# A change to a kernel

A Trainium2 kernel in raw Bass. Each change is traced through the code before it is run; then its result is given, and at the end why.

## The inputs

From the reference program:

~~~python
kernel_name = 'mk_gnn_resnorm_d4_gnn_r32_7d5563'
~~~

The reference program's inputs, by name, type and shape:

~~~text
x: float32 [128, 512]
src: int32 [4096]
dst: int32 [4096]
edge_attr_64: float32 [4096, 64]
L0_gnn_Wq: float32 [512, 512]
L0_gnn_bq: float32 [512]
L0_gnn_Wk: float32 [512, 512]
L0_gnn_bk: float32 [512]
L0_gnn_Wv: float32 [512, 512]
L0_gnn_bv: float32 [512]
L0_gnn_Wo: float32 [512, 512]
L0_gnn_bo: float32 [512]
L0_gnn_W1: float32 [512, 1024]
L0_gnn_b1: float32 [1024]
L0_gnn_W2: float32 [1024, 512]
L0_gnn_b2: float32 [512]
L0_gnn_g1: float32 [512]
L0_gnn_be1: float32 [512]
L0_gnn_g2: float32 [512]
L0_gnn_be2: float32 [512]
L1_gnn_W1: float32 [1088, 512]
L1_gnn_b1: float32 [512]
L1_gnn_W2: float32 [512, 512]
L1_gnn_b2: float32 [512]
L1_gnn_W3: float32 [1024, 512]
L1_gnn_b3: float32 [512]
L1_gnn_W4: float32 [512, 512]
L1_gnn_b4: float32 [512]
L1_gnn_gamma: float32 [512]
L1_gnn_beta: float32 [512]
L2_gnn_W1: float32 [512, 128]
L2_gnn_b1: float32 [128]
L2_gnn_W2: float32 [128, 512]
L2_gnn_b2: float32 [512]
L3_gnn_W_self: float32 [512, 512]
L3_gnn_W_neigh: float32 [512, 512]
L3_gnn_bias: float32 [512]
L3_gnn_gamma: float32 [512]
L3_gnn_beta: float32 [512]
~~~

## The kernel

This version passes the check below. Parts that the changes do not touch are left out, as marked.

~~~python
import concourse.bass as bass
from concourse import mybir
from contextlib import ExitStack
F32 = mybir.dt.float32
F32R = mybir.dt.float32r
BF16 = mybir.dt.bfloat16
I32 = mybir.dt.int32
ALU = mybir.AluOpType
ACT = mybir.ActivationFunctionType
AX = mybir.AxisListType
P = 128
N = 128
D = 512
KC = D // P
E = 4096
ET = E // P
EDIM = 64
HEADS = 8
HEAD = D // HEADS
FF = 2 * D
FC = FF // P
HID2 = 128
EPS = 1e-5
GT = 4
GE = GT * P
G = E // GE
LAG2 = 2
LAG3 = 4
HALF = KC * GE
TINY = 2.0 ** -63
ROWS = ["L0_gnn_bv", "L0_gnn_bo", "L0_gnn_g1", "L0_gnn_be1", "L0_gnn_b2", "L0_gnn_g2", "L0_gnn_be2",
        "L1_gnn_b2", "L1_gnn_b4", "L1_gnn_gamma", "L1_gnn_beta", "L2_gnn_b2",
        "L3_gnn_bias", "L3_gnn_gamma", "L3_gnn_beta"]
COLS = [("L0_gnn_bq", KC), ("L0_gnn_bk", KC), ("L0_gnn_b1", FC), ("L1_gnn_b1", KC), ("L1_gnn_b3", KC)]
def gnn_kernel(nc, a, out):
    ctx = ExitStack()
    with ctx:
        def sb(name, shape, dt=F32):
            return ctx.enter_context(nc.sbuf_tensor(name, shape, dt))
        def sem(name):
            return ctx.enter_context(nc.semaphore(name))
        Z = sb("Z", [P, 2, 2 * HALF])
        T = sb("T", [P, 2 * HALF])
        Dg = sb("Dg", [P, GT, N], F32R)
# ... lines 45 to 50 left out
        xs = sb("xs", [P, D])
        xT = sb("xT", [P, KC, N])
        xw = sb("xw", [P, D])
        y = sb("y", [P, D])
        iota_row = sb("iota_row", [P, P])
        iota_col = sb("iota_col", [P, 1])
        ident = sb("ident", [P, P])
        dcol = sb("dcol", [P, ET], I32)
# ... lines 59 to 68 left out
        tiny = sb("tiny", [P, 1])
        small_n = sb("small_n", [P, 2, N])
        Z0, Z1 = Z[:, 0, :], Z[:, 1, :]
        def chunks(v, k):
            return v.rearrange("p (c n) -> p c n", c=k)
        def stage(*tensors):
            with ExitStack() as st:
                made = []
                for name, words, dt in tensors:
                    t = st.enter_context(nc.sbuf_tensor(name, [P, words], dt))
                    made.append(t[:, :])
            return [t for t, (name, _, _) in zip(made, tensors) if not name.startswith("pad")]
        W = KC * D
# ... lines 82 to 84 left out
        Hhi, Hlo, Mhi, Mlo, W2hi, W2lo, Ahi, Alo, Bhi, Blo, ST, DT, EAT = stage(
            ("Hhi", 2 * W, F32R),
            ("Hlo", 2 * W, F32R),
            ("Mhi", W, F32R), ("Mlo", W, F32R),
            ("W2hi", W, F32R), ("W2lo", W, F32R),
            ("Ahi", D, F32R), ("Alo", D, F32R), ("Bhi", D, F32R), ("Blo", D, F32R),
            ("ST", E, F32R), ("DT", E, F32R),
            ("EAT", E, F32R))
        WsT, WnT, tail, WsR, WnR, W4, G1, G2, W3 = stage(
            ("WsT", W, F32), ("WnT", W, F32), ("tail", 2 * W, F32), ("pad1", 5 * W, F32),
            ("WsR", W, F32), ("WnR", W, F32), ("W4", W, F32), ("G1", D, F32), ("G2", D, F32),
            ("pad2", 2 * D, F32), ("W3", 2 * W, F32))
        stage_bytes = ctx.enter_context(nc.sbuf_tensor("stages", [P, 15 * W], F32))
        Wq, Wk, Wv, Wo, W4, WsR, WnR, WsT, WnT, G1 = (chunks(w, KC) for w in (Wq, Wk, Wv, Wo, W4, WsR, WnR, WsT, WnT, G1))
        W2hi, W2lo = chunks(W2hi, KC), chunks(W2lo, KC)
        W3 = chunks(W3, 2 * KC)
        Hhi, Hlo = (h.rearrange("p (a k n) -> p a k n", a=2, k=KC) for h in (Hhi, Hlo))
        Mhi, Mlo = chunks(Mhi, GT), chunks(Mlo, GT)
# ... lines 103 to 115 left out
        ffT = chunks(MB[:, 2 * D:4 * D], FC)
        xb = MA[:, D:2 * D]
        xb_late = tail[:, 7 * D:8 * D]
        Wc_raw = y
        idrow = [idrow0[0:1, :], T[0:1, :].bitcast(I32)]
        rowvec8 = chunks(rowvec8[0:1, :], 8)
        rowvec = sb("rowvec", [1, 2, D])
        ux = tail[:, 0:D]
        zu = tail[:, D:2 * D]
        tu = tail[:, 2 * D:3 * D]
        uT = chunks(tail[:, 3 * D:4 * D], KC)
        aggT = chunks(tail[:, 4 * D:5 * D], KC)
        agg_sb = tail[:, 5 * D:6 * D]
        r1g = tail[:, 6 * D + HID2:6 * D + 2 * HID2]
        p1g = tail[:, 6 * D + 2 * HID2:6 * D + 3 * HID2]
        nmT = chunks(tail[:, 7 * D:8 * D], KC)
        bank = [ctx.enter_context(nc.psum_tensor(f"bank{i}", [P, D], F32)) for i in range(8)]
        AGG, ST1, ST2 = bank[0], [bank[1], bank[2], bank[7]], bank[3:7]
        def quarter(b, j):
            return b[:, P * j:P * (j + 1)]
        col = {}
        at = 0
# ... lines 138 to 143 left out
        S = {}
        for name in ("x_in ids_in vecs_in ea_in wq_in wk_in wv_in wo_in f1_in f2_in w1ab_in wc_in w2_in w3_in w4_in g_in ws_in wn_in b1g_in "
                     "out_stored consts ident_ready x_transposed xT_ready cols_done cols_ready q_done k_done v_done "
                     "qk_ready v_ready onehot_bf ct_done ct_read scores_done scores_read s_centred exp_done attn_ready ao_done ao_ready wo_done "
                     "stat_ready rstd_ready nx_ready nT_done nT_ready f1_done ff_ready f2_done "
                     "ids_row bc_ready st_ready ea_hi ea_split ea_T ea_Tready w2_hi w2_split c_split ab_done ab_ready "
                     "graphT_ready graphT_done graph_ready deg_ready dinv_ready "
                     "z1_done z1_read z2_done z2_read sig1 sig2 log1 log2 tanh1 tanh2 h_mul h_hi h_lo m_mul m_hi m_lo m_lo_last m_oh agg_done st1_all "
                     "ux_done ux_ready agg_ready aggT_done aggT_ready u_done zu_ready u_act u_ready o_done "
                     "g0_done g0_ready g1_done g1_ready g2_done g2_ready g3_done nm_done nm_ready l3_done wt_done wt_ready y_final "
                     "dve_chain act_chain pool_chain").split():
            S[name] = sem(name)
        row_in = [sem(f"row_in{i}") for i in range(10)]
        row_out = sem("row_out")
        block = ctx.enter_context(nc.Block())
        def w_view(w):
            return w.rearrange("(c p) n -> p c n", p=P)
        def hop(eng, name):
            n = [0]
            def link(ins):
                n[0] += 1
                ins.then_inc(S[name], 1)
                eng.wait_ge(S[name], n[0])
            return link
        def z1(g):
            return chunks(Z[:, g % 2, 0:HALF], KC)
        def z2(g):
            return chunks(Z[:, g % 2, HALF:], GT)
        def units(g, j=0):
            return KC * g + j + (KC if g else 0)
        T1, T2 = chunks(T[:, 0:HALF], KC), chunks(T[:, HALF:], GT)
        @block.sync
        def _(sp):
            sp.dma_start(xs[:, :], a["x"]).then_inc(S["x_in"], 16)
            sp.dma_start(dcol[:, :], a["dst"].rearrange("(p t) -> p t", p=P)).then_inc(S["ids_in"], 16)
            sp.dma_start(Wq, w_view(a["L0_gnn_Wq"])).then_inc(S["wq_in"], 16)
            sp.wait_ge(S["vecs_in"], 16 * len(COLS))
            sp.dma_start(Wk, w_view(a["L0_gnn_Wk"])).then_inc(S["wk_in"], 16)
            sp.dma_start(ea_raw, a["edge_attr_64"].rearrange("(p t) n -> p t n", p=P)).then_inc(S["ea_in"], 16)
            sp.dma_start(Wv, w_view(a["L0_gnn_Wv"])).then_inc(S["wv_in"], 16)
            sp.dma_start(Wo, w_view(a["L0_gnn_Wo"])).then_inc(S["wo_in"], 16)
            sp.wait_ge(S["bc_ready"], 2)
            sp.dma_start(F1, w_view(a["L0_gnn_W1"])).then_inc(S["f1_in"], 16)
            sp.wait_ge(S["st_ready"], 2)
            sp.dma_start(W1ab, w_view(a["L1_gnn_W1"][0:2 * D, :])).then_inc(S["w1ab_in"], 16)
            sp.wait_ge(S["ea_split"], 1)
            sp.dma_start(W2raw, w_view(a["L1_gnn_W2"])).then_inc(S["w2_in"], 16)
            sp.wait_ge(S["ea_T"], 8)
            sp.dma_start(F2, w_view(a["L0_gnn_W2"])).then_inc(S["f2_in"], 16)
            for i in range(8, 15):
                if i >= 10:
                    sp.wait_ge(row_out, i - 1)
                sp.dma_start(rowvec[0:1, i % 2, :], a[ROWS[i]].rearrange("(o n) -> o n", o=1)).then_inc(row_in[8 + i % 2], 16)
            sp.wait_ge(S["z1_done"], units(G))
            sp.dma_start(W3, w_view(a["L1_gnn_W3"])).then_inc(S["w3_in"], 16)
            sp.dma_start(W4, w_view(a["L1_gnn_W4"])).then_inc(S["w4_in"], 16)
            sp.dma_start(G1, w_view(a["L2_gnn_W1"])).then_inc(S["g_in"], 16)
            sp.dma_start(G2, a["L2_gnn_W2"]).then_inc(S["g_in"], 16)
            sp.dma_start(WsR, w_view(a["L3_gnn_W_self"])).then_inc(S["ws_in"], 16)
            sp.dma_start(WnR, w_view(a["L3_gnn_W_neigh"])).then_inc(S["wn_in"], 16)
            sp.wait_ge(S["y_final"], 1)
            sp.dma_start(out, y[:, :]).then_inc(S["out_stored"], 16)
            sp.wait_ge(S["out_stored"], 16)
        @block.gpsimd
        def _(pool):
            chain = hop(pool, "pool_chain")
            pool.iota(iota_row[:, :], pattern=[[1, P]], base=0, channel_multiplier=0,
                      allow_small_or_imprecise_dtypes=True).then_inc(S["consts"], 1)
            pool.iota(iota_col[:, :], pattern=[[0, 1]], base=0, channel_multiplier=1,
                      allow_small_or_imprecise_dtypes=True).then_inc(S["consts"], 1)
            pool.memset(mhalf[:, :], -0.5).then_inc(S["consts"], 1)
            pool.wait_ge(S["consts"], 3)
            def row(i):
                if i < 8:
                    pool.wait_ge(row_in[i], 16)
                    src = rowvec8[:, i, :]
                else:
                    pool.wait_ge(row_in[8 + i % 2], 16 * (i // 2 - 3))
                    src = rowvec[0:1, i % 2, :]
                pool.partition_broadcast(rows[:, slot[ROWS[i]], :], src).then_inc(row_out, 1)
            def inverse_root(k, src, dst, ready, signal):
                pool.wait_ge(ready, k)
                pool.tensor_tensor(dst, src, mhalf[:, :], ALU.pow).then_inc(signal, 1)
            norms = [0]
            def norm():
                norms[0] += 1
                inverse_root(norms[0], mv[:, 1:2], rstd[:, :], S["stat_ready"], S["rstd_ready"])
            pool.wait_ge(S["ids_row"], 32)
            pool.partition_broadcast(src_bc, idrow[0]).then_inc(S["bc_ready"], 1)
            pool.partition_broadcast(dst_bc, idrow[1]).then_inc(S["bc_ready"], 1)
            row(0)
            pool.wait_ge(S["ea_hi"], 1)
            pool.tensor_tensor(EAs[:, :, EDIM:], ea_raw, EAs[:, :, 0:EDIM], ALU.subtract).then_inc(S["ea_split"], 1)
            for i in range(1, 8):
                row(i)
            inverse_root(1, small[:, 1:2], small[:, 2:3], S["deg_ready"], S["dinv_ready"])
            norm()
            pool.wait_ge(S["w2_hi"], 1)
            pool.tensor_tensor(W2lo[:, :, :], W2raw, W2hi.bitcast(F32), ALU.subtract).then_inc(S["w2_split"], 1)
            norm()
            norm()
            pool.wait_ge(S["nx_ready"], 3)
            for i in range(8, 15):
                row(i)
            def low(dst, z, high, signal):
                pool.tensor_tensor(dst, z, high.bitcast(F32), ALU.subtract).then_inc(signal, 1)
            for s in range(G + LAG2):
                if 1 <= s < G:
                    for h in range(2):
                        pool.wait_ge(S["h_hi"], 2 * s + h + 1)
                        e = slice(GE // 2 * h, GE // 2 * (h + 1))
                        low(Hlo[:, s % 2, :, e], z1(s)[:, :, e], Hhi[:, s % 2, :, e], S["h_lo"])
                if s >= LAG2:
                    g = s - LAG2
                    for h in range(1 if g == G - 1 else 2):
                        pool.wait_ge(S["m_hi"], 2 * g + h + 1)
                        t = slice(GT // 2 * h, GT // 2 * (h + 1))
                        low(Mlo[:, t, :], z2(g)[:, t, :], Mhi[:, t, :], S["m_lo"])
            for _ in range(5):
                norm()
        @block.scalar
        def _(act):
            act.dma_start(scol[:, :], a["src"].rearrange("(p t) -> p t", p=P)).then_inc(S["ids_in"], 16)
            act.dma_start(idrow[1], a["dst"].rearrange("(o n) -> o n", o=1)).then_inc(S["ids_row"], 16)
            act.dma_start(idrow[0], a["src"].rearrange("(o n) -> o n", o=1)).then_inc(S["ids_row"], 16)
            for name, k in COLS:
# ... lines 270 to 275 left out
            def bias_out(dst, src, name, j, func=ACT.Identity):
                return act.activation(dst, src, func, bias=cols[:, col[name] + j:col[name] + j + 1])
# ... lines 278 to 300 left out
            act.wait_ge(S["w2_in"], 16)
            act.activation(W2hi[:, :, :], W2raw, ACT.Copy).then_inc(S["w2_hi"], 1)
            def mish(g1, g2):
                t2 = T1 if g2 == G - 1 else T2
                if g1 is not None:
                    act.wait_ge(S["z1_read"], units(g1 + 1))
                    if g1 >= 1:
                        act.wait_ge(S["h_mul"], 2 * g1)
                    act.activation(T1, z1(g1), ACT.Sigmoid, scale=-1.0).then_inc(S["sig1"], 1)
                if g2 is not None:
                    for h in range(2):
                        act.wait_ge(S["z2_read"], GT * g2 + 2 * (h + 1))
                        if g2 == G - 1:
                            act.wait_ge(S["h_mul"], 2 * G)
                        elif g2 >= 1:
                            act.wait_ge(S["m_mul"], 2 * g2)
                        t = slice(2 * h, 2 * (h + 1))
                        act.activation(t2[:, t, :], z2(g2)[:, t, :], ACT.Sigmoid, scale=-1.0).then_inc(S["sig2"], 1)
                if g1 is not None:
                    act.wait_ge(S["sig1"], g1 + 2)
                    act.activation(T1, T1, ACT.Ln, bias=tiny[:, 0:1]).then_inc(S["log1"], 1)
                if g2 is not None:
                    act.wait_ge(S["sig2"], 2 * (g2 + 1))
                    act.activation(t2, t2, ACT.Ln, bias=tiny[:, 0:1]).then_inc(S["log2"], 1)
                act.preload_act_table_set("sigmoid_and_others")
                if g1 is not None:
                    act.wait_ge(S["log1"], g1 + 2)
                    for h in range(2):
                        e = slice(GE // 2 * h, GE // 2 * (h + 1))
                        act.activation(T1[:, :, e], T1[:, :, e], ACT.Tanh, scale=-1.0).then_inc(S["tanh1"], 1)
                if g2 is not None:
                    act.wait_ge(S["log2"], g2 + 1)
                    for h in range(2):
                        t = slice(2 * h, 2 * (h + 1))
                        act.activation(t2[:, t, :], t2[:, t, :], ACT.Tanh, scale=-1.0).then_inc(S["tanh2"], 1)
            for h in range(2):
                e = slice(GE // 2 * h, GE // 2 * (h + 1))
                act.wait_ge(S["z1_read"], KC * (h + 1))
                act.activation(T1[:, :, e], z1(0)[:, :, e], ACT.Sigmoid, scale=-1.0).then_inc(S["sig1"], 1)
                act.wait_ge(S["sig1"], h + 1)
                act.activation(T1[:, :, e], T1[:, :, e], ACT.Ln, bias=tiny[:, 0:1]).then_inc(S["log1"], 1)
                act.preload_act_table_set("sigmoid_and_others")
                act.wait_ge(S["log1"], h + 1)
                act.activation(T1[:, :, e], T1[:, :, e], ACT.Tanh, scale=-1.0).then_inc(S["tanh1"], 1)
            for g in range(1, G - 1):
                mish(g, g - LAG2 if g >= LAG2 else None)
            mish(G - 1, None)
            for g in range(G - 1 - LAG2, G):
                mish(None, g)
            act.wait_ge(S["zu_ready"], 1)
            act.activation(tu, zu, ACT.Sigmoid, scale=-1.0).then_inc(S["act_chain"], 1)
            act.wait_ge(S["act_chain"], 1)
            act.activation(tu, tu, ACT.Ln, bias=tiny[:, 0:1]).then_inc(S["act_chain"], 1)
            act.wait_ge(S["act_chain"], 2)
            act.activation(tu, tu, ACT.Tanh, scale=-1.0).then_inc(S["u_act"], 1)
        @block.tensor
        def _(pe):
            mm = nc.tensor.matmul
            def transpose4(dst, src, signal):
                for c in range(KC):
                    last = nc.tensor.transpose(quarter(dst, c), src[:, P * c:P * (c + 1)], ident[:, :])
                last.then_inc(signal, 1)
            def nodes_by(dst, lhs, rhs, signal, parts=KC):
                for c in range(parts):
                    last = mm(dst[:, :], lhs[:, c, :], rhs[:, c, :], start=c == 0, stop=c == parts - 1)
                last.then_inc(signal, 1)
            def features_by(dst, j0, js, w, rhs, parts, signal, c0=0):
                for j in js:
                    for c in range(parts):
                        last = mm(quarter(dst, j - j0), w[:, c0 + c, P * j:P * (j + 1)], rhs[:, c, :], start=c == 0, stop=c == parts - 1)
                last.then_inc(signal, 1)
            pe.wait_ge(S["ident_ready"], 1)
            pe.wait_ge(S["x_in"], 16)
            transpose4(bank[1], xs, S["x_transposed"])
            pe.wait_ge(S["vecs_in"], 16 * len(COLS))
            nc.tensor.transpose(bank[7][:, 0:24], vecs[:, :], ident[0:24, 0:24]).then_inc(S["cols_done"], 1)
            pe.wait_ge(S["xT_ready"], 1)
            pe.wait_ge(S["wq_in"], 16)
# ... lines 379 to 393 left out
            def edge_transposes(lo, hi):
                for q in range(lo, hi):
                    if q >= 2:
                        pe.wait_ge(S["ea_Tready"], q - 1)
                    for k in range(4):
                        last = nc.tensor.transpose(quarter(bank[5 + q % 2], k), EAs[:, 4 * q + k, :], ident[:, :])
                    last.then_inc(S["ea_T"], 1)
# ... lines 401 to 432 left out
            pe.wait_ge(S["ab_ready"], 2)
            pe.wait_ge(S["c_split"], 1)
            pe.wait_ge(S["w2_split"], 1)
            def first_layer(g):
                halves = 2 if g == 0 else 1
                width = GE // halves
                for i in range(halves * KC):
                    half, j = i // KC, i % KC
                    edges = slice(GE * g + width * half, GE * g + width * (half + 1))
                    u = units(g) + i
                    if u >= 3:
                        pe.wait_ge(S["z1_read"], u - 2)
                    f = slice(P * j, P * (j + 1))
                    terms = [(Chi, EAT), (Clo, EAT), (Ahi, ST), (Alo, ST), (Bhi, DT), (Blo, DT)]
                    for k, (w, x) in enumerate(terms):
                        if u == 0 and w is Bhi:
                            pe.wait_ge(S["ab_ready"], 4)
                        last = mm(ST1[u % 3][:, 0:width], w[:, f], x[:, edges], start=k == 0, stop=k == len(terms) - 1)
                    last.then_inc(S["z1_done"], 1)
            def second_layer(g, h):
                pe.wait_ge(S["h_lo"], 2 * g + h + 1)
                hh, hl = Hhi[:, g % 2], Hlo[:, g % 2]
                for t in (2 * h, 2 * h + 1):
                    if g >= 1:
                        pe.wait_ge(S["z2_read"], GT * (g - 1) + t + 1)
                    e = slice(P * t, P * (t + 1))
                    for c in range(KC):
                        for i, (x, w) in enumerate([(hh, W2hi), (hh, W2lo), (hl, W2hi)]):
                            last = mm(ST2[t][:, :], x[:, c, e], w[:, c, :], start=c == 0 and i == 0, stop=c == KC - 1 and i == 2)
                    last.then_inc(S["z2_done"], 1)
            def sum_messages(g):
                pe.wait_ge(S["m_oh"], g + 1)
                for t in range(GT):
                    pe.wait_ge(S["m_lo"], 2 * g + (1 if t < GT // 2 or g == G - 1 else 2))
                    if g == G - 1 and t == GT // 2:
                        pe.wait_ge(S["m_lo_last"], 1)
                    mm(AGG[:, :], Dg[:, t, :], Mhi[:, t, :], start=g == 0 and t == 0, stop=False)
                    last = mm(AGG[:, :], Dg[:, t, :], Mlo[:, t, :], start=False, stop=g == G - 1 and t == GT - 1)
                last.then_inc(S["agg_done"], 1)
            def turn(q):
                w = WsR if q < KC else WnR
                if q >= 2:
                    pe.wait_ge(S["wt_ready"], q - 1)
                for k in range(KC):
                    last = nc.tensor.transpose(quarter(bank[3 + q % 2], k), w[:, k, P * (q % KC):P * (q % KC + 1)], ident[:, :])
                last.then_inc(S["wt_done"], 1)
            for s in range(G + LAG2):
                if s < G:
                    first_layer(s)
                if s >= LAG2:
                    second_layer(s - LAG2, 0)
                    if LAG3 <= s <= G:
                        sum_messages(s - LAG3)
                    second_layer(s - LAG2, 1)
            sum_messages(G - 3)
            pe.wait_ge(S["w3_in"], 16)
            pe.wait_ge(S["z1_read"], units(G))
            features_by(bank[7], 0, range(KC), W3, xT, KC, S["ux_done"])
            sum_messages(G - 2)
            pe.wait_ge(S["ws_in"], 16)
            pe.wait_ge(S["wn_in"], 16)
            pe.wait_ge(S["z2_read"], GT * G)
            for q in range(2 * KC):
                turn(q)
            sum_messages(G - 1)
            pe.wait_ge(S["agg_ready"], 1)
            transpose4(bank[1], agg_sb, S["aggT_done"])
            pe.wait_ge(S["aggT_ready"], 1)
            features_by(bank[2], 0, range(KC), W3, aggT, KC, S["u_done"], c0=KC)
            pe.wait_ge(S["u_ready"], 1)
            pe.wait_ge(S["w4_in"], 16)
            nodes_by(bank[5], uT, W4, S["o_done"])
            pe.wait_ge(S["nx_ready"], 5)
            for j in range(KC):
                last = mm(quarter(bank[1], j), xs[:, P * j:P * (j + 1)], Ahat[:, :], start=True, stop=True)
            last.then_inc(S["g0_done"], 1)
            pe.wait_ge(S["g0_ready"], 1)
            pe.wait_ge(S["g_in"], 32)
            for c in range(KC):
                last = mm(bank[3][:, 0:HID2], xT[:, c, :], G1[:, c, :], start=c == 0, stop=c == KC - 1)
            last.then_inc(S["g1_done"], 1)
            pe.wait_ge(S["g1_ready"], 1)
            mm(bank[4][:, 0:N], r1g, Ahat[:, :], start=True, stop=True).then_inc(S["g2_done"], 1)
            pe.wait_ge(S["g2_ready"], 1)
            mm(bank[5][:, :], p1g, G2, start=True, stop=True).then_inc(S["g3_done"], 1)
# ... lines 518 to 530 left out
        def _(dve):
# ... lines 532 to 534 left out
            def norm(src, dst):
                norms[0] += 1
                chain(v.bn_stats(stats[:, :], src))
                chain(v.bn_aggr(mv[:, :], stats[:, :]))
                v.tensor_scalar(mv[:, 1:2], mv[:, 1:2], EPS, None, ALU.add).then_inc(S["stat_ready"], 1)
                dve.wait_ge(S["rstd_ready"], norms[0])
                return v.tensor_scalar(dst, src, mv[:, 0:1], rstd[:, 0:1], ALU.subtract, ALU.mult)
            def norm_gain(src, dst, gain, plus):
                norms[0] += 1
                chain(v.bn_stats(stats[:, :], src))
                chain(v.bn_aggr(mv[:, :], stats[:, :]))
                v.tensor_scalar(mv[:, 1:2], mv[:, 1:2], EPS, None, ALU.add).then_inc(S["stat_ready"], 1)
                chain(v.scalar_tensor_tensor(out=src, in0=src, scalar=mv[:, 0:1], in1=gain, op0=ALU.subtract, op1=ALU.mult))
                dve.wait_ge(S["rstd_ready"], norms[0])
                return v.scalar_tensor_tensor(out=dst, in0=src, scalar=rstd[:, 0:1], in1=plus, op0=ALU.mult, op1=ALU.add)
            def r(name):
                return rows[:, slot[name], :]
# ... lines 552 to 560 left out
            def node_hot(one, ids):
                v.tensor_scalar(one[:, :].rearrange("n (t p) -> n t p", p=P), ids.rearrange("n (p t) -> n t p", p=P),
                                iota_col[:, 0:1], None, ALU.is_equal).then_inc(S["st_ready"], 1)
# ... lines 564 to 627 left out
            def z1_out(g, j):
                dve.wait_ge(S["z1_done"], units(g, j) + 1)
                if j == 0 and g >= 2:
                    dve.wait_ge(S["h_lo"], 2 * (g - 1))
                c = col["L1_gnn_b1"] + j
                v.tensor_scalar(z1(g)[:, j, :], ST1[units(g, j) % 3][:, :], cols[:, c:c + 1], None, ALU.add).then_inc(S["z1_read"], 1)
            def z1_out_half(h, j):
                u = KC * h + j
                dve.wait_ge(S["z1_done"], u + 1)
                c = col["L1_gnn_b1"] + j
                v.tensor_scalar(z1(0)[:, j, GE // 2 * h:GE // 2 * (h + 1)], ST1[u % 3][:, 0:GE // 2], cols[:, c:c + 1], None,
                                ALU.add).then_inc(S["z1_read"], 1)
            def z2_out(g, t):
                dve.wait_ge(S["z2_done"], GT * g + t + 1)
                if t == 0 and g >= 2:
                    dve.wait_ge(S["m_lo"], 2 * (g - 1))
                v.tensor_tensor(z2(g)[:, t, :], ST2[t][:, :], r("L1_gnn_b2"), ALU.add).then_inc(S["z2_read"], 1)
            def h_product(g, h):
                e = slice(GE // 2 * h, GE // 2 * (h + 1))
                dve.wait_ge(S["tanh1"], 2 * g + h + 1)
                v.tensor_tensor(z1(g)[:, :, e], z1(g)[:, :, e], T1[:, :, e], ALU.mult).then_inc(S["h_mul"], 1)
            def h_high(g, h):
                e = slice(GE // 2 * h, GE // 2 * (h + 1))
                dve.wait_ge(S["h_mul"], 2 * g + h + 1)
                if g >= 2:
                    dve.wait_ge(S["z2_done"], GT * (g - 1))
                v.tensor_copy(Hhi[:, g % 2, :, e], z1(g)[:, :, e]).then_inc(S["h_hi"], 1)
                if g == 0:
                    dve.wait_ge(S["h_hi"], h + 1)
                    v.tensor_tensor(Hlo[:, 0, :, e], z1(0)[:, :, e], Hhi[:, 0, :, e].bitcast(F32), ALU.subtract).then_inc(S["h_lo"], 1)
            def m_product(g, h):
                t = slice(2 * h, 2 * (h + 1))
                dve.wait_ge(S["tanh2"], 2 * g + h + 1)
                v.tensor_tensor(z2(g)[:, t, :], z2(g)[:, t, :], (T1 if g == G - 1 else T2)[:, t, :], ALU.mult).then_inc(S["m_mul"], 1)
            def one_hot(g):
                if g >= 1:
                    dve.wait_ge(S["agg_done"], g)
                v.tensor_tensor(Dg[:, :, :], dcol[:, GT * g:GT * (g + 1)].unsqueeze(2).to_broadcast([P, GT, N]),
                                iota_row[:, :].unsqueeze(1).to_broadcast([P, GT, N]), ALU.is_equal).then_inc(S["m_oh"], 1)
            def m_high(g, h):
                t = slice(2 * h, 2 * (h + 1))
                dve.wait_ge(S["m_mul"], 2 * g + h + 1)
                v.tensor_copy(Mhi[:, t, :], z2(g)[:, t, :]).then_inc(S["m_hi"], 1)
                if g == G - 1 and h == 1:
                    dve.wait_ge(S["m_hi"], 2 * g + h + 1)
                    v.tensor_tensor(Mlo[:, t, :], z2(g)[:, t, :], Mhi[:, t, :].bitcast(F32), ALU.subtract).then_inc(S["m_lo_last"], 1)
            for s in range(G + LAG2 + 1):
                gh, g2, gm = s - 1, s - LAG2, s - 1 - LAG2
                if s == 0:
                    for i in range(2 * KC):
                        z1_out_half(i // KC, i % KC)
                elif s < G:
                    for j in range(KC):
                        z1_out(s, j)
                late = s >= G
                if 0 <= gh < G:
                    h_product(gh, 0)
                    h_high(gh, 0)
                if 0 <= g2 < G:
                    z2_out(g2, 0)
                if 0 <= gh < G:
                    h_product(gh, 1)
                    h_high(gh, 1)
                if 0 <= g2 < G:
                    z2_out(g2, 1)
                    if late:
                        z2_out(g2, 2)
                        z2_out(g2, 3)
                if gm >= 0:
                    if gm == G - 1:
                        for q in range(2 * KC):
                            dve.wait_ge(S["wt_done"], q + 1)
                            if q == 0:
                                dve.wait_ge(S["z2_done"], GT * G)
                            v.tensor_copy((WsT if q < KC else WnT)[:, q % KC, :], bank[3 + q % 2][:, :]).then_inc(S["wt_ready"], 1)
                        one_hot(gm)
                    m_product(gm, 0)
                if 0 <= g2 < G and not late:
                    z2_out(g2, 2)
                if gm == G - 1:
                    m_high(gm, 0)
                if gm >= 0:
                    m_product(gm, 1)
                if 0 <= g2 < G and not late:
                    z2_out(g2, 3)
                if gm >= 0:
                    if gm < G - 1:
                        one_hot(gm)
                        m_high(gm, 0)
                    m_high(gm, 1)
            dve.wait_ge(S["ux_done"], 1)
            c = col["L1_gnn_b3"]
            v.tensor_tensor(chunks(ux, KC), bank[7][:, :].rearrange("p (j n) -> p j n", j=KC),
                            cols[:, c:c + KC].unsqueeze(2).to_broadcast([P, KC, N]), ALU.add).then_inc(S["ux_ready"], 1)
            dve.wait_ge(row_out, 15)
            chain(v.tensor_tensor(xw[:, :], xs[:, :], r("L1_gnn_b4"), ALU.add))
            chain(v.tensor_tensor(xb_late, xs[:, :], r("L1_gnn_beta"), ALU.add))
            dve.wait_ge(S["agg_done"], G)
            v.tensor_copy(agg_sb, AGG[:, :]).then_inc(S["agg_ready"], 1)
            dve.wait_ge(S["aggT_done"], 1)
            v.tensor_copy(aggT.rearrange("p c n -> p (c n)"), bank[1][:, :]).then_inc(S["aggT_ready"], 1)
            dve.wait_ge(S["u_done"], 1)
            dve.wait_ge(S["ux_ready"], 1)
            v.tensor_tensor(zu, bank[2][:, :], ux, ALU.add).then_inc(S["zu_ready"], 1)
            dve.wait_ge(S["u_act"], 1)
            v.tensor_tensor(uT.rearrange("p c n -> p (c n)"), zu, tu, ALU.mult).then_inc(S["u_ready"], 1)
            dve.wait_ge(S["o_done"], 1)
            chain(v.tensor_tensor(y[:, :], bank[5][:, :], xw[:, :], ALU.add))
            chain(norm_gain(y[:, :], y[:, :], r("L1_gnn_gamma"), xb_late))
            norm(y[:, :], xs[:, :]).then_inc(S["nx_ready"], 2)
            dve.wait_ge(S["g0_done"], 1)
            v.tensor_copy(xT[:, :, :].rearrange("p c n -> p (c n)"), bank[1][:, :]).then_inc(S["g0_ready"], 1)
# ... lines 740 to 760 left out
def kernel(**inputs):
# ... lines 762 to 767 left out
    for name, value in inputs.items():
        v = np.ascontiguousarray(value)
        arrays[f"in_{name}"] = v
        args[name] = nc.dram_tensor(f"in_{name}", v.shape, mb.dt.from_np(v.dtype), kind="ExternalInput").ap()
    out = nc.dram_tensor("out_0", (N, D), F32, kind="ExternalOutput").ap()
# ... lines 773 to 776 left out
~~~

## The check

Each version is built for the chip and then run in the instruction-level simulator with its race detector on. The run must end, and the outputs must be finite and agree with the reference within bounds. A version can fail by a data race, a semaphore race, a deadlock, NaN or inf, wrong values, a read of memory that it has not written, or a refusal by the build. The simulator fills memory that was never written with NaN and refuses most reads of bytes that still belong to an earlier tile. The race detector takes semaphore waits and drains, with what follows from them, as order. Queue order serves between TensorE's matmuls and transposes, except in the row-tile case below; on another engine it does not order a compute instruction's write after an earlier compute instruction's read, whatever the distance. It also counts as data races, when nothing orders them, two engines on one PSUM bank and 32-partition quadrant, reads included; two matmuls from different row tiles of one tiling mode into one bank and quadrant; and two Pool instructions in which different Q7 cores both read or both write the same 16 partitions, the cores being counted from each operand's start partition. A wait on an engine's compute instruction covers its earlier compute instructions. Most reads of SBUF or PSUM bytes last written under another tensor's name are refused, padding included.

## Change 1, to the kernel above

~~~diff
--- before.py
+++ after.py
@@ -28,6 +28,7 @@
 LAG3 = 4
 HALF = KC * GE
 TINY = 2.0 ** -63
+TOP = 11.0
 ROWS = ["L0_gnn_bv", "L0_gnn_bo", "L0_gnn_g1", "L0_gnn_be1", "L0_gnn_b2", "L0_gnn_g2", "L0_gnn_be2",
         "L1_gnn_b2", "L1_gnn_b4", "L1_gnn_gamma", "L1_gnn_beta", "L2_gnn_b2",
         "L3_gnn_bias", "L3_gnn_gamma", "L3_gnn_beta"]
@@ -116,6 +117,8 @@
         ffT = chunks(MB[:, 2 * D:4 * D], FC)
         xb = MA[:, D:2 * D]
         xb_late = tail[:, 7 * D:8 * D]
+        Dg6, Dg7 = chunks(y[:, :], GT), chunks(xw[:, :], GT)
+        den = [tail[:, 2 * D:3 * D], tail[:, 3 * D:4 * D]]
         Wc_raw = y
         idrow = [idrow0[0:1, :], T[0:1, :].bitcast(I32)]
         rowvec8 = chunks(rowvec8[0:1, :], 8)
@@ -131,6 +134,7 @@
         nmT = chunks(tail[:, 7 * D:8 * D], KC)
         bank = [ctx.enter_context(nc.psum_tensor(f"bank{i}", [P, D], F32)) for i in range(8)]
         AGG, ST1, ST2 = bank[0], [bank[1], bank[2], bank[7]], bank[3:7]
+        TURN = (bank[3], bank[4], bank[6], bank[0])
         def quarter(b, j):
             return b[:, P * j:P * (j + 1)]
         col = {}
@@ -148,7 +152,7 @@
                      "stat_ready rstd_ready nx_ready nT_done nT_ready f1_done ff_ready f2_done "
                      "ids_row bc_ready st_ready ea_hi ea_split ea_T ea_Tready w2_hi w2_split c_split ab_done ab_ready "
                      "graphT_ready graphT_done graph_ready deg_ready dinv_ready "
-                     "z1_done z1_read z2_done z2_read sig1 sig2 log1 log2 tanh1 tanh2 h_mul h_hi h_lo m_mul m_hi m_lo m_lo_last m_oh agg_done st1_all "
+                     "z1_done z1_read z2_done z2_read sig1 sig2 log1 log2 tanh1 tanh2 h_mul h_hi h_lo m_mul m_hi m_lo m_oh oh_late e_exp e_top e_q e_den e_inv e_zq e_zq_last m_exp agg_done st1_all "
                      "ux_done ux_ready agg_ready aggT_done aggT_ready u_done zu_ready u_act u_ready o_done "
                      "g0_done g0_ready g1_done g1_ready g2_done g2_ready g3_done nm_done nm_ready l3_done wt_done wt_ready y_final "
                      "dve_chain act_chain pool_chain").split():
@@ -255,10 +259,15 @@
                         low(Hlo[:, s % 2, :, e], z1(s)[:, :, e], Hhi[:, s % 2, :, e], S["h_lo"])
                 if s >= LAG2:
                     g = s - LAG2
-                    for h in range(1 if g == G - 1 else 2):
+                    if g >= G - 2:
+                        continue
+                    for h in range(2):
                         pool.wait_ge(S["m_hi"], 2 * g + h + 1)
                         t = slice(GT // 2 * h, GT // 2 * (h + 1))
                         low(Mlo[:, t, :], z2(g)[:, t, :], Mhi[:, t, :], S["m_lo"])
+            for t in range(GT - 1):
+                pool.wait_ge(S["e_q"], t + 1)
+                pool.tensor_tensor(z2(G - 1)[:, t, :], z2(G - 1)[:, t, :], T2[:, t, :], ALU.mult).then_inc(S["e_zq"], 1)
             for _ in range(5):
                 norm()
         @block.scalar
@@ -301,7 +310,6 @@
             act.wait_ge(S["w2_in"], 16)
             act.activation(W2hi[:, :, :], W2raw, ACT.Copy).then_inc(S["w2_hi"], 1)
             def mish(g1, g2):
-                t2 = T1 if g2 == G - 1 else T2
                 if g1 is not None:
                     act.wait_ge(S["z1_read"], units(g1 + 1))
                     if g1 >= 1:
@@ -310,18 +318,16 @@
                 if g2 is not None:
                     for h in range(2):
                         act.wait_ge(S["z2_read"], GT * g2 + 2 * (h + 1))
-                        if g2 == G - 1:
-                            act.wait_ge(S["h_mul"], 2 * G)
-                        elif g2 >= 1:
+                        if g2 >= 1:
                             act.wait_ge(S["m_mul"], 2 * g2)
                         t = slice(2 * h, 2 * (h + 1))
-                        act.activation(t2[:, t, :], z2(g2)[:, t, :], ACT.Sigmoid, scale=-1.0).then_inc(S["sig2"], 1)
+                        act.activation(T2[:, t, :], z2(g2)[:, t, :], ACT.Sigmoid, scale=-1.0).then_inc(S["sig2"], 1)
                 if g1 is not None:
                     act.wait_ge(S["sig1"], g1 + 2)
                     act.activation(T1, T1, ACT.Ln, bias=tiny[:, 0:1]).then_inc(S["log1"], 1)
                 if g2 is not None:
                     act.wait_ge(S["sig2"], 2 * (g2 + 1))
-                    act.activation(t2, t2, ACT.Ln, bias=tiny[:, 0:1]).then_inc(S["log2"], 1)
+                    act.activation(T2, T2, ACT.Ln, bias=tiny[:, 0:1]).then_inc(S["log2"], 1)
                 act.preload_act_table_set("sigmoid_and_others")
                 if g1 is not None:
                     act.wait_ge(S["log1"], g1 + 2)
@@ -332,7 +338,7 @@
                     act.wait_ge(S["log2"], g2 + 1)
                     for h in range(2):
                         t = slice(2 * h, 2 * (h + 1))
-                        act.activation(t2[:, t, :], t2[:, t, :], ACT.Tanh, scale=-1.0).then_inc(S["tanh2"], 1)
+                        act.activation(T2[:, t, :], T2[:, t, :], ACT.Tanh, scale=-1.0).then_inc(S["tanh2"], 1)
             for h in range(2):
                 e = slice(GE // 2 * h, GE // 2 * (h + 1))
                 act.wait_ge(S["z1_read"], KC * (h + 1))
@@ -345,14 +351,32 @@
             for g in range(1, G - 1):
                 mish(g, g - LAG2 if g >= LAG2 else None)
             mish(G - 1, None)
-            for g in range(G - 1 - LAG2, G):
-                mish(None, g)
+            mish(None, G - 3)
+            for h in range(2):
+                act.wait_ge(S["z2_read"], GT * (G - 2) + 2 * (h + 1))
+                act.wait_ge(S["h_mul"], 2 * G)
+                t = slice(2 * h, 2 * (h + 1))
+                act.activation(T1[:, t, :], z2(G - 2)[:, t, :], ACT.Sigmoid, scale=-1.0).then_inc(S["sig2"], 1)
+            act.wait_ge(S["sig2"], 2 * (G - 1))
+            act.activation(T1, T1, ACT.Ln, bias=tiny[:, 0:1]).then_inc(S["log2"], 1)
+            act.preload_act_table_set("exp_and_others")
+            def last_exp(t):
+                act.wait_ge(S["e_top"], t + 1)
+                act.activation(T2[:, t, :], T2[:, t, :], ACT.Exp).then_inc(S["e_exp"], 1)
+            last_exp(0)
+            act.wait_ge(S["log2"], G - 1)
+            for h in range(2):
+                t = slice(2 * h, 2 * (h + 1))
+                act.activation(T1[:, t, :], T1[:, t, :], ACT.Tanh, scale=-1.0).then_inc(S["tanh2"], 1)
+                last_exp(h + 1)
+            last_exp(3)
             act.wait_ge(S["zu_ready"], 1)
-            act.activation(tu, zu, ACT.Sigmoid, scale=-1.0).then_inc(S["act_chain"], 1)
-            act.wait_ge(S["act_chain"], 1)
-            act.activation(tu, tu, ACT.Ln, bias=tiny[:, 0:1]).then_inc(S["act_chain"], 1)
-            act.wait_ge(S["act_chain"], 2)
-            act.activation(tu, tu, ACT.Tanh, scale=-1.0).then_inc(S["u_act"], 1)
+            act.activation(tu, tu, ACT.Exp).then_inc(S["u_act"], 1)
+            for q in range(2 * KC):
+                if q == 0:
+                    act.wait_ge(S["z2_done"], GT * G)
+                act.wait_ge(S["wt_done"], q + 1)
+                act.activation((WsT if q < KC else WnT)[:, q % KC, :], TURN[q % 4][:, :], ACT.Copy).then_inc(S["wt_ready"], 1)
         @block.tensor
         def _(pe):
             mm = nc.tensor.matmul
@@ -369,6 +393,10 @@
                     for c in range(parts):
                         last = mm(quarter(dst, j - j0), w[:, c0 + c, P * j:P * (j + 1)], rhs[:, c, :], start=c == 0, stop=c == parts - 1)
                 last.then_inc(signal, 1)
+            def keep_warm(n, b):
+                idle = ident[:, :].bitcast(BF16)
+                for _ in range(n):
+                    mm(b[:, :], idle[:, 0:P], idle.unsqueeze(1).to_broadcast([P, 2, 2 * P]), start=True, stop=True)
             pe.wait_ge(S["ident_ready"], 1)
             pe.wait_ge(S["x_in"], 16)
             transpose4(bank[1], xs, S["x_transposed"])
@@ -433,10 +461,10 @@
             pe.wait_ge(S["ab_ready"], 2)
             pe.wait_ge(S["c_split"], 1)
             pe.wait_ge(S["w2_split"], 1)
-            def first_layer(g):
+            def first_layer(g, lo=0, hi=None):
                 halves = 2 if g == 0 else 1
                 width = GE // halves
-                for i in range(halves * KC):
+                for i in range(lo, halves * KC if hi is None else hi):
                     half, j = i // KC, i % KC
                     edges = slice(GE * g + width * half, GE * g + width * (half + 1))
                     u = units(g) + i
@@ -463,51 +491,70 @@
             def sum_messages(g):
                 pe.wait_ge(S["m_oh"], g + 1)
                 for t in range(GT):
-                    pe.wait_ge(S["m_lo"], 2 * g + (1 if t < GT // 2 or g == G - 1 else 2))
-                    if g == G - 1 and t == GT // 2:
-                        pe.wait_ge(S["m_lo_last"], 1)
+                    pe.wait_ge(S["m_lo"], 2 * g + (1 if t < GT // 2 else 2))
                     mm(AGG[:, :], Dg[:, t, :], Mhi[:, t, :], start=g == 0 and t == 0, stop=False)
-                    last = mm(AGG[:, :], Dg[:, t, :], Mlo[:, t, :], start=False, stop=g == G - 1 and t == GT - 1)
+                    last = mm(AGG[:, :], Dg[:, t, :], Mlo[:, t, :], start=False, stop=False)
                 last.then_inc(S["agg_done"], 1)
+            def sum_late(g, t):
+                return mm(AGG[:, :], (Dg6 if g == G - 2 else Dg7)[:, t, :], z2(g)[:, t, :], start=False, stop=g == G - 1 and t == GT - 1)
             def turn(q):
                 w = WsR if q < KC else WnR
-                if q >= 2:
-                    pe.wait_ge(S["wt_ready"], q - 1)
+                if q >= 4:
+                    pe.wait_ge(S["wt_ready"], q - 3)
                 for k in range(KC):
-                    last = nc.tensor.transpose(quarter(bank[3 + q % 2], k), w[:, k, P * (q % KC):P * (q % KC + 1)], ident[:, :])
+                    last = nc.tensor.transpose(quarter(TURN[q % 4], k), w[:, k, P * (q % KC):P * (q % KC + 1)], ident[:, :])
                 last.then_inc(S["wt_done"], 1)
-            for s in range(G + LAG2):
+            first_layer(0)
+            first_layer(1)
+            first_layer(2, 0, 1)
+            second_layer(0, 0)
+            first_layer(2, 1, 2)
+            second_layer(0, 1)
+            first_layer(2, 2, KC)
+            for s in range(LAG2 + 1, G + LAG2):
                 if s < G:
                     first_layer(s)
-                if s >= LAG2:
-                    second_layer(s - LAG2, 0)
-                    if LAG3 <= s <= G:
-                        sum_messages(s - LAG3)
-                    second_layer(s - LAG2, 1)
+                second_layer(s - LAG2, 0)
+                if LAG3 <= s <= G:
+                    sum_messages(s - LAG3)
+                second_layer(s - LAG2, 1)
             sum_messages(G - 3)
             pe.wait_ge(S["w3_in"], 16)
             pe.wait_ge(S["z1_read"], units(G))
-            features_by(bank[7], 0, range(KC), W3, xT, KC, S["ux_done"])
-            sum_messages(G - 2)
-            pe.wait_ge(S["ws_in"], 16)
-            pe.wait_ge(S["wn_in"], 16)
-            pe.wait_ge(S["z2_read"], GT * G)
-            for q in range(2 * KC):
-                turn(q)
-            sum_messages(G - 1)
+            features_by(bank[7], 0, (0, 1), W3, xT, KC, S["ux_done"])
+            pe.wait_ge(S["oh_late"], 2)
+            for t in range(GT):
+                pe.wait_ge(S["m_mul"], 2 * (G - 2) + (1 if t < GT // 2 else 2))
+                sum_late(G - 2, t)
+            for t in range(GT):
+                pe.wait_ge(S["m_exp"], t + 1)
+                last = sum_late(G - 1, t)
+            last.then_inc(S["agg_done"], 1)
+            features_by(bank[7], 0, (2,), W3, xT, KC, S["ux_done"])
             pe.wait_ge(S["agg_ready"], 1)
             transpose4(bank[1], agg_sb, S["aggT_done"])
+            features_by(bank[7], 0, (3,), W3, xT, KC, S["ux_done"])
             pe.wait_ge(S["aggT_ready"], 1)
             features_by(bank[2], 0, range(KC), W3, aggT, KC, S["u_done"], c0=KC)
+            pe.wait_ge(S["ws_in"], 16)
+            pe.wait_ge(S["z2_read"], GT * G)
+            for q in range(KC):
+                turn(q)
+            keep_warm(8, bank[5])
             pe.wait_ge(S["u_ready"], 1)
             pe.wait_ge(S["w4_in"], 16)
             nodes_by(bank[5], uT, W4, S["o_done"])
+            pe.wait_ge(S["wn_in"], 16)
+            for q in range(KC, 2 * KC):
+                turn(q)
+            keep_warm(12, bank[1])
             pe.wait_ge(S["nx_ready"], 5)
             for j in range(KC):
                 last = mm(quarter(bank[1], j), xs[:, P * j:P * (j + 1)], Ahat[:, :], start=True, stop=True)
             last.then_inc(S["g0_done"], 1)
             pe.wait_ge(S["g0_ready"], 1)
             pe.wait_ge(S["g_in"], 32)
+            pe.wait_ge(S["wt_ready"], 2 * KC)
             for c in range(KC):
                 last = mm(bank[3][:, 0:HID2], xT[:, c, :], G1[:, c, :], start=c == 0, stop=c == KC - 1)
             last.then_inc(S["g1_done"], 1)
@@ -658,79 +705,127 @@
             def m_product(g, h):
                 t = slice(2 * h, 2 * (h + 1))
                 dve.wait_ge(S["tanh2"], 2 * g + h + 1)
-                v.tensor_tensor(z2(g)[:, t, :], z2(g)[:, t, :], (T1 if g == G - 1 else T2)[:, t, :], ALU.mult).then_inc(S["m_mul"], 1)
+                v.tensor_tensor(z2(g)[:, t, :], z2(g)[:, t, :], (T1 if g == G - 2 else T2)[:, t, :], ALU.mult).then_inc(S["m_mul"], 1)
             def one_hot(g):
-                if g >= 1:
+                if 1 <= g < G - 2:
                     dve.wait_ge(S["agg_done"], g)
-                v.tensor_tensor(Dg[:, :, :], dcol[:, GT * g:GT * (g + 1)].unsqueeze(2).to_broadcast([P, GT, N]),
-                                iota_row[:, :].unsqueeze(1).to_broadcast([P, GT, N]), ALU.is_equal).then_inc(S["m_oh"], 1)
+                dst, signal = {G - 2: (Dg6, S["oh_late"]), G - 1: (Dg7, S["oh_late"])}.get(g, (Dg[:, :, :], S["m_oh"]))
+                v.tensor_tensor(dst, dcol[:, GT * g:GT * (g + 1)].unsqueeze(2).to_broadcast([P, GT, N]),
+                                iota_row[:, :].unsqueeze(1).to_broadcast([P, GT, N]), ALU.is_equal).then_inc(signal, 1)
             def m_high(g, h):
                 t = slice(2 * h, 2 * (h + 1))
                 dve.wait_ge(S["m_mul"], 2 * g + h + 1)
                 v.tensor_copy(Mhi[:, t, :], z2(g)[:, t, :]).then_inc(S["m_hi"], 1)
-                if g == G - 1 and h == 1:
-                    dve.wait_ge(S["m_hi"], 2 * g + h + 1)
-                    v.tensor_tensor(Mlo[:, t, :], z2(g)[:, t, :], Mhi[:, t, :].bitcast(F32), ALU.subtract).then_inc(S["m_lo_last"], 1)
-            for s in range(G + LAG2 + 1):
+            def h_out(g, h):
+                h_product(g, h)
+                h_high(g, h)
+            for i in range(2 * KC):
+                z1_out_half(i // KC, i % KC)
+            for j in range(3):
+                z1_out(1, j)
+            h_out(0, 0)
+            z1_out(1, 3)
+            h_out(0, 1)
+            z1_out(2, 0)
+            z2_out(0, 0)
+            z2_out(0, 1)
+            z1_out(2, 1)
+            z2_out(0, 2)
+            z2_out(0, 3)
+            z1_out(2, 2)
+            h_out(1, 0)
+            z1_out(2, 3)
+            h_out(1, 1)
+            for s in range(LAG2 + 1, G):
                 gh, g2, gm = s - 1, s - LAG2, s - 1 - LAG2
-                if s == 0:
-                    for i in range(2 * KC):
-                        z1_out_half(i // KC, i % KC)
-                elif s < G:
-                    for j in range(KC):
-                        z1_out(s, j)
-                late = s >= G
-                if 0 <= gh < G:
-                    h_product(gh, 0)
-                    h_high(gh, 0)
-                if 0 <= g2 < G:
-                    z2_out(g2, 0)
-                if 0 <= gh < G:
-                    h_product(gh, 1)
-                    h_high(gh, 1)
-                if 0 <= g2 < G:
-                    z2_out(g2, 1)
-                    if late:
-                        z2_out(g2, 2)
-                        z2_out(g2, 3)
-                if gm >= 0:
-                    if gm == G - 1:
-                        for q in range(2 * KC):
-                            dve.wait_ge(S["wt_done"], q + 1)
-                            if q == 0:
-                                dve.wait_ge(S["z2_done"], GT * G)
-                            v.tensor_copy((WsT if q < KC else WnT)[:, q % KC, :], bank[3 + q % 2][:, :]).then_inc(S["wt_ready"], 1)
-                        one_hot(gm)
-                    m_product(gm, 0)
-                if 0 <= g2 < G and not late:
-                    z2_out(g2, 2)
-                if gm == G - 1:
-                    m_high(gm, 0)
-                if gm >= 0:
-                    m_product(gm, 1)
-                if 0 <= g2 < G and not late:
-                    z2_out(g2, 3)
-                if gm >= 0:
-                    if gm < G - 1:
-                        one_hot(gm)
-                        m_high(gm, 0)
-                    m_high(gm, 1)
-            dve.wait_ge(S["ux_done"], 1)
+                for j in range(KC):
+                    z1_out(s, j)
+                h_out(gh, 0)
+                z2_out(g2, 0)
+                h_out(gh, 1)
+                z2_out(g2, 1)
+                m_product(gm, 0)
+                z2_out(g2, 2)
+                m_product(gm, 1)
+                z2_out(g2, 3)
+                one_hot(gm)
+                m_high(gm, 0)
+                m_high(gm, 1)
+            h_out(G - 1, 0)
+            z2_out(G - 2, 0)
+            h_out(G - 1, 1)
+            for t in range(1, GT):
+                z2_out(G - 2, t)
+            m_product(G - 3, 0)
+            m_product(G - 3, 1)
+            one_hot(G - 3)
+            m_high(G - 3, 0)
+            m_high(G - 3, 1)
+            one_hot(G - 2)
+            one_hot(G - 1)
+            def last_out(t):
+                z2_out(G - 1, t)
+                dve.wait_ge(S["z2_read"], GT * (G - 1) + t + 1)
+                if t == 0:
+                    dve.wait_ge(S["m_mul"], 2 * (G - 2))
+                v.tensor_scalar(T2[:, t, :], z2(G - 1)[:, t, :], TOP, None, ALU.min).then_inc(S["e_top"], 1)
+            last_out(0)
+            last_out(1)
+            def last_tiles(*tiles):
+                for t in tiles:
+                    dve.wait_ge(S["e_exp"], t + 1)
+                    v.scalar_tensor_tensor(out=T2[:, t, :], in0=T2[:, t, :], scalar=2.0, in1=T2[:, t, :],
+                                           op0=ALU.add, op1=ALU.mult).then_inc(S["e_q"], 1)
+                for t in tiles:
+                    dve.wait_ge(S["e_q"], t + 1)
+                    if t >= 2:
+                        dve.wait_ge(S["m_exp"], t - 1)
+                    v.tensor_scalar(den[t % 2], T2[:, t, :], 2.0, None, ALU.add).then_inc(S["e_den"], 1)
+                    if t == GT - 1:
+                        v.tensor_tensor(z2(G - 1)[:, t, :], z2(G - 1)[:, t, :], T2[:, t, :], ALU.mult).then_inc(S["e_zq_last"], 1)
+                for t in tiles:
+                    dve.wait_ge(S["e_den"], t + 1)
+                    v.reciprocal(den[t % 2], den[t % 2]).then_inc(S["e_inv"], 1)
+            def last_quotients(*tiles):
+                for t in tiles:
+                    dve.wait_ge(S["e_inv"], t + 1)
+                    if t < GT - 1:
+                        dve.wait_ge(S["e_zq"], t + 1)
+                    else:
+                        dve.wait_ge(S["e_zq_last"], 1)
+                    v.tensor_tensor(z2(G - 1)[:, t, :], z2(G - 1)[:, t, :], den[t % 2], ALU.mult).then_inc(S["m_exp"], 1)
+            dve.wait_ge(S["z2_done"], GT * (G - 1))
+            last_tiles(0, 1)
+            last_out(2)
+            m_product(G - 2, 0)
+            m_product(G - 2, 1)
+            last_quotients(0, 1)
+            last_out(3)
+            last_tiles(2)
+            last_tiles(3)
+            last_quotients(2, 3)
+            dve.wait_ge(S["agg_done"], G - 1)
+            v.tensor_copy(agg_sb, AGG[:, :]).then_inc(S["agg_ready"], 1)
+            dve.wait_ge(row_out, 15)
+            chain(v.tensor_tensor(xw[:, :], xs[:, :], r("L1_gnn_b4"), ALU.add))
+            dve.wait_ge(S["aggT_done"], 1)
+            v.tensor_copy(aggT.rearrange("p c n -> p (c n)"), bank[1][:, :]).then_inc(S["aggT_ready"], 1)
+            dve.wait_ge(S["ux_done"], 3)
             c = col["L1_gnn_b3"]
             v.tensor_tensor(chunks(ux, KC), bank[7][:, :].rearrange("p (j n) -> p j n", j=KC),
                             cols[:, c:c + KC].unsqueeze(2).to_broadcast([P, KC, N]), ALU.add).then_inc(S["ux_ready"], 1)
-            dve.wait_ge(row_out, 15)
-            chain(v.tensor_tensor(xw[:, :], xs[:, :], r("L1_gnn_b4"), ALU.add))
             chain(v.tensor_tensor(xb_late, xs[:, :], r("L1_gnn_beta"), ALU.add))
-            dve.wait_ge(S["agg_done"], G)
-            v.tensor_copy(agg_sb, AGG[:, :]).then_inc(S["agg_ready"], 1)
-            dve.wait_ge(S["aggT_done"], 1)
-            v.tensor_copy(aggT.rearrange("p c n -> p (c n)"), bank[1][:, :]).then_inc(S["aggT_ready"], 1)
             dve.wait_ge(S["u_done"], 1)
             dve.wait_ge(S["ux_ready"], 1)
-            v.tensor_tensor(zu, bank[2][:, :], ux, ALU.add).then_inc(S["zu_ready"], 1)
+            chain(v.tensor_tensor(zu, bank[2][:, :], ux, ALU.add))
+            v.tensor_scalar(tu, zu, TOP, None, ALU.min).then_inc(S["zu_ready"], 1)
             dve.wait_ge(S["u_act"], 1)
-            v.tensor_tensor(uT.rearrange("p c n -> p (c n)"), zu, tu, ALU.mult).then_inc(S["u_ready"], 1)
+            uTf = uT.rearrange("p c n -> p (c n)")
+            chain(v.scalar_tensor_tensor(out=tu, in0=tu, scalar=2.0, in1=tu, op0=ALU.add, op1=ALU.mult))
+            v.tensor_tensor(uTf, zu, tu, ALU.mult)
+            chain(v.tensor_scalar(tu, tu, 2.0, None, ALU.add))
+            chain(v.reciprocal(tu, tu))
+            v.tensor_tensor(uTf, uTf, tu, ALU.mult).then_inc(S["u_ready"], 1)
             dve.wait_ge(S["o_done"], 1)
             chain(v.tensor_tensor(y[:, :], bank[5][:, :], xw[:, :], ALU.add))
             chain(norm_gain(y[:, :], y[:, :], r("L1_gnn_gamma"), xb_late))
~~~

### Trace

1. Hunks in order.
   - `TOP`.
   - Aliases `Dg6`=y, `Dg7`=xw, `den`=tail[2D:4D].
   - `TURN`=banks 3,4,6,0.
   - Semaphores `oh_late`, `e_*`, `m_exp`; `m_lo_last` removed.
   - Pool: no Mlo for groups 6 and 7; multiplies z2(7)[t] by T2[t], t=0..2.
   - ACT: group 6 through T1, group 7 through Exp on T2, `tu` Exp, then eight bank copies to WsT/WnT.
   - PE: `keep_warm`, split `first_layer`, reordered prologue, `sum_late`, `ux_done` in three parts, turns after `u_done`.
   - DVE: new prologue and loop, last group by quotient, u by quotient.

2. Constants: G=8, GT=KC=4, GE=D=512, W=2048. `tail` lies on Hlo: Hlo slot 0 is tail[0:4D], slot 1 is tail[4D:8D]. WsT/WnT lie on Hhi.

3. Does the prologue deadlock? units(1)=8, units(2)=12.
   - PE u=11 needs z1_read 9; u=12 needs 10; `second_layer(0,0)` needs h_lo 1. DVE has done eight halves and `z1_out(1,0..2)` (z1_read 11), then `h_out(0,0)`.
   - u=13 needs 11, `second_layer(0,1)` needs h_lo 2, which follows `z1_out(1,3)` and `h_out(0,1)`.
   - u=14 needs 12 and u=15 needs 13, given by `z1_out(2,0)`.
   - ACT `mish(1,None)` needs z1_read 12 and h_mul 2, both present before `h_out(1,0)` waits tanh1 3.
   - `z1_out(3,0)` waits h_lo 4, from Pool after h_hi 4.
   It closes.

4. Middle and last trips. At s=7 DVE does `z1_out(7)`, `h_out(6)` (tanh1 13 from mish(6,4), which needs z2_read 20 and m_mul 8, done at s=6), z2_out(5), products of 4. Then `h_out(7)` waits z2_done 24, given by second_layer(5). `one_hot(5)` waits agg_done 5, given by `sum_messages(4)` at PE s=8, whose m_oh 5 and m_lo 10 come from s=7. No cycle.

5. Counts at the end. agg_done: groups 0..5 give 6, the late sum makes 7; DVE waits `G - 1`=7. sig2 is 12+2=14, waited as 14. log2 is 6+1=7, waited as 7. tanh2 reaches 14, as `m_product(6,1)` wants. m_mul 13 and 14 gate `sum_late(6,t)`. m_lo stops at 12, which `z2_out(7,0)` waits for. All agree.

6. Last-group handshake. ACT runs exp0 (e_top 1), tanh half 0, exp1 (e_top 2), tanh half 1, exp2 (e_top 3), exp3. DVE gives e_top 1 and 2, takes e_exp 1 and 2 in `last_tiles(0, 1)`, gives e_top 3, then uses tanh2 13 and 14. Pool gives e_zq 1, 2 after e_q 1, 2. `last_quotients(0, 1)` then makes m_exp 2, wanted by `last_tiles(3)`. No cycle.

7. Is T2 free when `last_out(0)` writes it? `dve.wait_ge(S["m_mul"], 2 * (G - 2))` =12 covers the group 5 reads. Pool multiplies z2(7)[t] after e_q; the DVE read for e_top is earlier on DVE and so covered. The quotient waits e_zq. Tile 3's product comes after e_exp 4, which follows e_top 4. Closed.

8. Do den writes hit live Hlo slot 0? Its last reader is second_layer(6); `dve.wait_ge(S["z2_done"], GT * (G - 1))` =28 covers it. Reuse of den[t%2] waits m_exp t-1. Reads are of bytes written as `tail`. agg_sb and aggT lie in slot 1, after z2_done 32. Closed.

9. Dg6/Dg7: one-hots in y and xw are signalled by oh_late 2. xw is rewritten only after agg_done 7, y after o_done. Both operands of `sum_late` are F32. Closed.

10. PSUM. Bank 7 parts complete one quarter at a time, so a start flag on another quarter clears no open sum. Bank 0 is turned only after PE waits agg_ready. Banks 3, 4, 6 follow z2_read 32; reuse waits `q - 3`; bank 3 for G1 follows wt_ready 8. keep_warm on bank 5 follows z2_read 32, on bank 1 aggT_ready. ident as bf16 is 256 wide, broadcast twice to 512 columns, one bank; values are 0 and 1. The output is [P,512] while the moving operand is [P,2,256]; the element counts match, and the Trainium skill does not say how a builder compares shapes. WsT writes follow z2_done 32, so Hhi is dead.

11. Values. With e=exp(min(z,11)), `(e+2)*e`=q and z*q/(q+2) is mish. e² is at most about 3.6e9, finite, and q+2 is at least 2.

12. The u tail on DVE, line by line. `zu` is chained. `tu` min signals zu_ready, ACT Exp gives u_act 1, DVE waits. The chained product puts q in `tu` and is waited. Next:
   `v.tensor_tensor(uTf, zu, tu, ALU.mult)` with no increment and no wait, reading tu;
   `chain(v.tensor_scalar(tu, tu, 2.0, None, ALU.add))`, writing all of tu.
   Is the write ordered after the first line's read? `hop` attaches the increment to the tensor_scalar and waits after it, so it cannot precede it. No semaphore wait lies between the two instructions. Both touch tail[2D:3D] on VectorE. By the check, queue order off TensorE does not order a write after an earlier read. The Trainium skill's Vector page also warns that the flush between ops is not a data-visibility fence. No drain is present. The pair stays unordered on every schedule.

13. Neighbours of that pair: the later `uTf` multiply in place follows chained waits that cover the first multiply's write, so it is ordered. The analogous q/den code in `last_tiles` avoids the hazard by writing +2 into `den` instead of T2.

14. Weighing: waits, counts, aliases and banks hold through the last group. The unordered read and rewrite of `tu` is certain and is met once the u activation runs. Values would probably be right, so the race detector is the forecast reporter. Smaller risk: a builder objection to the keep_warm shapes, and left-out lines. Forecast: a data race on `tu`.

Verdict before the run: it fails with a data race (chance of passing: 7 in 100).

### Result

The version passed the check.

## Why change 1 passed

A near version failed with a data race:

~~~text
PsumBankConflict: PSUM bank conflict (core 0): PE WRITE(bank7) and the earlier DVE READ(bank7) both use PSUM bank 7, partitions 0-31, and nothing orders them: the earlier instruction is DVE instruction #215 and engine PE is only synchronized with DVE instructions through #214.
Prior Instruction I-2056 : DVE TensorTensor wait:S[ux_done]>=3 out=[dt.float32@tail_set:[[4096, 128], [1, 512]]] in=[dt.float32@bank7_set:[[512, 128], [1, 512]], dt.float32@cols_set+20:[[24, 128], [1, 4], [0, 128]]] op=AluOpType.add  update:S[ux_ready]++1
[cut]
~~~

From that version to this one:

~~~diff
--- before.py
+++ after.py
@@ -541,5 +541,5 @@
             for q in range(KC):
                 turn(q)
-            keep_warm(12, bank[7])
+            keep_warm(8, bank[5])
             pe.wait_ge(S["u_ready"], 1)
             pe.wait_ge(S["w4_in"], 16)
@@ -548,5 +548,5 @@
             for q in range(KC, 2 * KC):
                 turn(q)
-            keep_warm(12, bank[7])
+            keep_warm(12, bank[1])
             pe.wait_ge(S["nx_ready"], 5)
             for j in range(KC):
~~~

The printed message shows the easiest break: the filler matmuls of `keep_warm`, which write a bank and carry no wait. In the near version the first call wrote bank 7, while DVE instruction #215 read bank 7 to make `ux`. PE knew DVE only through #214, likely the copy signalled by `aggT_ready`. The next wait that covers #215 is `pe.wait_ge(S["u_ready"], 1)`, which stands after that call. The message and the check give the rule: PE and another engine on one PSUM bank and quadrant need an order, reads included.

This version calls `keep_warm(8, bank[5])`. The last DVE read of bank 5 before it is in `z2_out(G - 1, 2)`, covered by `pe.wait_ge(S["z2_read"], GT * G)` before the turns. `nodes_by` then restarts bank 5 on the same engine. The second call uses bank 1, whose DVE copy into `aggT` is covered by `pe.wait_ge(S["aggT_ready"], 1)`. Bank 5 there would meet the read into `y`. Bank 7 there would already be covered by `u_ready`.

The read of `tu` into `uTf` and the following in-place rewrite of `tu` drew no report. No printed line puts a wait between them, and the result does not say why the detector accepts them.

On a chip. No chip run of this version is shown, and a pass in the simulator leaves that open.

The trace in hindsight. The forecast drawn from step 12 went wrong. Step 12 ended "The pair stays unordered on every schedule" for `v.tensor_tensor(uTf, zu, tu, ALU.mult)` and `chain(v.tensor_scalar(tu, tu, 2.0, None, ALU.add))`. Its reading of the code is right: no wait lies between them. The check's wording also points that way, and the run drew no report for this pair; nothing printed shows for certain why. What could have been checked is the support. The Vector page's warning measures a read after a write on one engine, while this pair is a write after a read; the same page says the next op does not start until the pipe empties, though it adds that a next op that is not held starts earlier, so the page does not settle the pair either way. Step 12 borrowed the warning for the opposite direction, and step 14 called the fault certain.

Step 10 did reach the banks of `keep_warm` and named `z2_read` 32 and `aggT_ready`, the waits that keep both calls safe. It did not note that bank 7 would have been open at the first call. The counts in steps 3 to 8 stand.

To carry over. When filler matmuls are added, find the last read of their bank by another engine and the TensorE wait before the call that covers it. A measured read-after-write warning is not evidence about a write after a read on the same engine.
